# A change to a kernel

A Trainium2 kernel in raw Bass. Each change is traced through the code before it is run; then its result is given, and at the end why.

## The inputs

From the reference program:

~~~python
kernel_name = 'mk_lm_tower_d2_tok_ids768_r4_0a9972'
~~~

The reference program's inputs, by name, type and shape:

~~~text
x: int32 [32, 128]
L0_tok_emb_table: float32 [50257, 192]
L0_tok_ln_gamma: float32 [192]
L0_tok_ln_beta: float32 [192]
L0_attn_w_qkv: float32 [192, 576]
L0_attn_b_qkv: float32 [576]
L0_attn_w_proj: float32 [192, 192]
L0_attn_b_proj: float32 [192]
L0_ffn_Wqk: float32 [192, 384]
L0_ffn_bqk: float32 [384]
L0_ffn_Wv: float32 [3, 192, 64]
L0_ffn_bv: float32 [3, 64]
L0_ffn_conv_w: float32 [64, 1, 3]
L0_ffn_conv_b: float32 [64]
L0_ffn_glob: float32 [4, 64]
L0_ffn_pos_bias: float32 [64, 64]
L0_ffn_Wg1: float32 [192, 32]
L0_ffn_bg1: float32 [32]
L0_ffn_Wg2: float32 [32, 3]
L0_ffn_bg2: float32 [3]
L0_ffn_Wp: float32 [192, 192]
L0_ffn_bp: float32 [192]
L1_attn_ln_w: float32 [192]
L1_attn_w_comp: float32 [192, 128]
L1_attn_w_qkv: float32 [128, 576]
L1_attn_w_reso: float32 [128, 48]
L1_attn_qn_w: float32 [16]
L1_attn_kn_w: float32 [16]
L1_attn_w_outgate: float32 [128, 192]
L1_attn_head_decay: float32 [12]
L1_attn_temperature: float32 [1]
L1_attn_w_proj: float32 [192, 192]
L1_attn_memn_w: float32 [192]
L1_attn_ffn_ln_w: float32 [192]
L1_attn_w1: float32 [192, 512]
L1_attn_w2: float32 [192, 512]
L1_attn_w3: float32 [512, 192]
L1_ffn_ln1_g: float32 [192]
L1_ffn_ln1_b: float32 [192]
L1_ffn_in_proj_w: float32 [576, 192]
L1_ffn_in_proj_b: float32 [576]
L1_ffn_out_proj_w: float32 [192, 192]
L1_ffn_out_proj_b: float32 [192]
L1_ffn_ln2_g: float32 [192]
L1_ffn_ln2_b: float32 [192]
L1_ffn_router_w: float32 [8, 192]
L1_ffn_router_b: float32 [8]
L1_ffn_w1: float32 [8, 192, 768]
L1_ffn_b1: float32 [8, 768]
L1_ffn_w2: float32 [8, 768, 192]
L1_ffn_b2: float32 [8, 192]
~~~

## The kernel

This version passes the check below. Parts that the changes do not touch are left out, as marked.

~~~python
from contextlib import ExitStack
import concourse.bass as bass
import numpy as np
from concourse import mybir
F32 = mybir.dt.float32
BF16 = mybir.dt.bfloat16
I32 = mybir.dt.int32
U32 = mybir.dt.uint32
ALU = mybir.AluOpType
ACT = mybir.ActivationFunctionType
X = mybir.AxisListType.X
RMAX = bass.bass_isa.ReduceOp.max
RADD = bass.bass_isa.ReduceOp.add
P = 128
T = 32
D = 192
# ... lines 17 to 22 left out
TE, HE = 3, 64
LAT, HID = 128, 512
E, FF = 8, 768
FC = FF // P
# ... lines 27 to 30 left out
def per(g, n, k):
    return g * n + k
# ... lines 33 to 45 left out
        return np.eye(P, dtype=np.float32)
# ... lines 47 to 74 left out
def tower(nc, a, out):
    with ExitStack() as ctx:
# ... lines 77 to 80 left out
        bank = [ctx.enter_context(nc.psum_tensor(f"bank{i}", [P, 512], F32)) for i in range(8)]
# ... lines 82 to 426 left out
        def tensor_attn(pe):
# ... lines 428 to 508 left out
            def scores(t):
# ... lines 510 to 512 left out
                for j in range(4):
# ... lines 514 to 516 left out
                    s = slice(32 * j, 32 * j + 32)
# ... lines 518 to 522 left out
            def times_v(t):
# ... lines 524 to 528 left out
                nc.tensor.matmul(ps[:, 0:D], ones_m128[:, :], vq, start=True, stop=False, skip_group_check=True)
                for j in range(4):
                    for k in range(3):
                        head = 4 * k + j
                        mm = nc.tensor.matmul(ps[:, head * DH:(head + 1) * DH], pq[:, (4 * t + j) % 16, k * P:(k + 1) * P],
                                              vq[:, head * DH:(head + 1) * DH], start=False,
                                              stop=(j == 3 and k == 2), skip_group_check=True)
# ... lines 536 to 564 left out
        def scalar_attn(act):
# ... lines 566 to 571 left out
            for g in range(NG):
                for o in range(6):
# ... lines 574 to 577 left out
                    nc.scalar.activation(tq[:, o, :], bank[1 + r % 5][:, :], ACT.Identity, bias=bqk[:, o:o + 1],
# ... lines 579 to 582 left out
            for g in range(NG):
                for u in range(16):
                    act.wait_ge(b_bias, 16 * g + u + 1)
                    for k in range(3):
                        s = bank[u % 4][:, k * P:(k + 1) * P]
                        ins = nc.scalar.activation(s, s, ACT.Exp, bias=nbias[:, u, k:k + 1], scale=col(SS),
# ... lines 589 to 626 left out
        W = Region(R2)
# ... lines 628 to 638 left out
        W = Region(R3)
# ... lines 640 to 646 left out
        WID = D + 2
# ... lines 648 to 662 left out
        loads_f = [
# ... lines 664 to 667 left out
            (fw_p[:, 0, :], AP["L0_ffn_Wp"][0:P, :]), (fw_p[0:HE, 1, :], AP["L0_ffn_Wp"][P:D, :]),
            (fw_p[HE:P, 1, :], AP["L0_ffn_Wp"][P:D, :]),
            (fw_g2, AP["L0_ffn_Wg2"].rearrange("a b -> (a b)").partition_broadcast(P)), (fb_g2, rows("L0_ffn_bg2")),
            (fb_qk[:, 0:1], column("L0_ffn_bqk", 0, P)), (fb_qk[:, 1:2], column("L0_ffn_bqk", D, P)),
            (fb_qk[0:HE, 2:3], column("L0_ffn_bqk", P, HE)), (fb_qk[0:HE, 3:4], column("L0_ffn_bqk", D + P, HE)),
            (fb_qk[HE:P, 2:3], column("L0_ffn_bqk", P, HE)), (fb_qk[HE:P, 3:4], column("L0_ffn_bqk", D + P, HE)),
            (fb_vg[:, 0:D], AP["L0_ffn_bv"].rearrange("e n -> (e n)").partition_broadcast(P)),
            (fb_vg[:, D:VG], rows("L0_ffn_bg1")), (fb_p, rows("L0_ffn_bp")),
            (f_conv[0:HE, :], AP["L0_ffn_conv_w"].rearrange("n a k -> n (a k)")),
            (f_convb[0:HE, :], column("L0_ffn_conv_b", 0, HE)), (f_mask, AP["causal"]),
        ]
        loads_l = [
# ... lines 680 to 684 left out
            (l_fnw[0:HE, 1:2], column("L1_attn_ffn_ln_w", P, HE)), (l_fnw[HE:P, 1:2], column("L1_attn_ffn_ln_w", P, HE)),
# ... lines 686 to 689 left out
        for dst, name in ((lw_1b, "L1_attn_w1"), (lw_2b, "L1_attn_w2")):
            for n in range(2):
                loads_l.append((dst[HE * n:HE * (n + 1), :].rearrange("p (f n) -> p f n", f=2),
# ... lines 693 to 704 left out
        for dst, name in ((x_ln2g, "L1_ffn_ln2_g"), (x_ln2b, "L1_ffn_ln2_b")):
            loads_m += [(dst[:, 0:1], column(name, 0, P)), (dst[0:HE, 1:2], column(name, P, HE)),
                        (dst[HE:P, 1:2], column(name, P, HE))]
# ... lines 708 to 732 left out
        def in_turns(eng, first, second, over=lambda: None):
            with eng.Fori(0, NG) as g:
                alternate(*[first(g, a) for a in streams])
                alternate(*[second(g, a) for a in streams])
                over()
        def in_turns_apart(eng, first, second, over=lambda: None, at_start=lambda: (), at_end=lambda: ()):
            p0, p1 = streams
            alternate(first(0, p0), iter(at_start()))
            over()
            with eng.Fori(0, NG - 1) as g:
                alternate(first(g, p1), second(g, p0))
                alternate(first(g + 1, p0), second(g, p1))
                over()
            alternate(first(NG - 1, p1), second(NG - 1, p0))
            alternate(second(NG - 1, p1), iter(at_end()))
            over()
        def in_turns_routed(eng, first, second, routed, over=lambda: None, at_start=lambda: ()):
            p0, p1 = streams
            alternate(first(0, p0, False), iter(at_start()))
            over()
            alternate(first(0, p1, False), second(0, p0, False))
            alternate(first(1, p0, True), second(0, p1, False))
            over()
            with eng.Fori(1, NG - 1) as g:
                alternate(first(g, p1, True), second(g, p0, True))
                alternate(first(g + 1, p0, True), second(g, p1, True))
                over()
            alternate(first(NG - 1, p1, True), second(NG - 1, p0, True))
# ... lines 761 to 792 left out
        def take_turned(a, b, dst, ready, scale=None, bias=None):
# ... lines 794 to 796 left out
            for c in range(2):
                kw = {} if bias is None else {"bias": bias[0:C, c:c + 1]}
# ... lines 799 to 801 left out
        def turn_doubled(a, src, b, ready):
            for i in range(M):
                w = slice(NM + i * P, NM + (i + 1) * P)
                nc.tensor.transpose(a.bank[b][:, i * P:(i + 1) * P], src[:, i, 0:P], ident[:, :])
                for n in range(2):
                    mm = nc.tensor.matmul(a.bank[b][HE * n:HE * (n + 1), w], src[:, i, P:D], ident[:, :], start=True, stop=True)
# ... lines 808 to 908 left out
        def vector_f_1(v, ch, g, a, f):
# ... lines 910 to 914 left out
            q0 = a.qkT[0:HE, 0, :].rearrange("p (t n) -> p t n", t=M)
            qc = a.qc[0:HE, :].rearrange("p (t n) -> p t n", t=M)
            ch.step(nc.vector.tensor_scalar(qc, q0, f_conv[0:HE, 1:2], f_convb[0:HE, 0:1], ALU.mult, ALU.add))
            ch.step(nc.vector.scalar_tensor_tensor(out=qc[:, :, 1:P], in0=q0[:, :, 0:P - 1], scalar=f_conv[0:HE, 0:1],
                                                   in1=qc[:, :, 1:P], op0=ALU.mult, op1=ALU.add))
            nc.vector.scalar_tensor_tensor(out=qc[:, :, 0:P - 1], in0=q0[:, :, 1:P], scalar=f_conv[0:HE, 2:3],
# ... lines 921 to 934 left out
        def vector_f_2(v, ch, g, a, f):
# ... lines 936 to 949 left out
            for i in range(M):
                v.wait_ge(f.scores, per(g, M, i + 1))
                for b, at in (((0, slice(0, 3, 2)), (1, slice(1, 2))), ((2, slice(0, 1)), (3, slice(1, 3))))[i]:
                    n = 2 if at in (slice(0, 3, 2), slice(1, 3)) else 1
                    ins = nc.vector.scalar_tensor_tensor(
                        out=a.s[:, i, at, :], in0=a.bank[b][:, 0:n * P].rearrange("p (e n) -> p e n", e=n),
                        scalar=HE ** -0.5, in1=f_mask.unsqueeze(1).to_broadcast([P, n, P]), op0=ALU.mult, op1=ALU.add)
# ... lines 957 to 982 left out
        def tensor_f_1(pe, g, a, f):
# ... lines 984 to 986 left out
            product(a, fw_qk, slice(0, P), a.bank[3][:, 0:NM]).then_inc(f.qk_p, 1)
# ... lines 988 to 995 left out
            for o, b in enumerate((P, D + P)):
                for c in range(2):
                    for i in range(M):
                        mm = nc.tensor.matmul(a.bank[1][HE * i:HE * (i + 1), o * P:(o + 1) * P], fw_qk[0:C, c, b:b + HE],
                                              a.xT[0:C, c, i * P:(i + 1) * P], start=(c == 0), stop=(c == 1))
            mm.then_inc(f.qk_p, 1)
            product(a, fw_qk, slice(D, D + P), a.bank[0][:, 0:NM]).then_inc(f.qk_p, 1)
# ... lines 1003 to 1005 left out
            lo, hi = slice(0, HE), slice(HE, P)
            t0, t1 = slice(0, P), slice(P, 2 * P)
# ... lines 1008 to 1015 left out
        def tensor_f_2(pe, g, a, f):
# ... lines 1017 to 1023 left out
            for i in range(M):
                pe.wait_ge(f.turned, per(g, M, i + 1))
                b = a.bank[2 * i + 1]
                for e in range(2):
                    nc.tensor.matmul(b[HE * e:HE * (e + 1), 0:P], a.vv[:, i, e * HE:(e + 1) * HE], a.pt[:, i, e, :], start=True,
                                     stop=True)
                nc.tensor.matmul(b[HE * i:HE * (i + 1), P:2 * P], a.vv[:, i, 2 * HE:D], a.pt[:, i, 2, :], start=True,
                                 stop=True).then_inc(f.y_p, 1)
            for i in range(M):
                half = slice(HE * i, HE * (i + 1))
# ... lines 1034 to 1038 left out
        def scalar_f_1(act, g, a, f):
# ... lines 1040 to 1043 left out
            nc.scalar.activation(a.qkT[:, 0, :], a.bank[3][:, 0:NM], ACT.Identity, bias=fb_qk[:, 0:1]).then_inc(f.qk, 1)
# ... lines 1045 to 1048 left out
            for o in range(2):
                ins = nc.scalar.activation(a.qkT[:, 2 + o, 0:P], a.bank[1][:, o * P:(o + 1) * P], ACT.Identity,
                                           bias=fb_qk[:, 2 + o:3 + o])
            ins.then_inc(f.qk, 1)
            act.wait_ge(f.qk_p, per(g, 3, 3))
            nc.scalar.activation(a.qkT[:, 1, :], a.bank[0][:, 0:NM], ACT.Identity, bias=fb_qk[:, 1:2]).then_inc(f.qk, 1)
        def scalar_f_2(act, g, a, f):
            act.wait_ge(f.gate_in, per(g, 2, 2))
            nc.scalar.activation(a.ge, a.gt, ACT.Exp).then_inc(f.gate_exp, 1)
            for i in range(M):
                act.wait_ge(f.rowmax, per(g, M, i + 1))
                for e in range(TE):
                    s = a.s[:, i, e, :]
                    ins = nc.scalar.activation(s, s, ACT.Exp, bias=a.nm[:, i, e:e + 1], accum_out=a.rsum[:, i, e:e + 1])
# ... lines 1063 to 1068 left out
            for i in range(M):
                act.wait_ge(f.y_p, per(g, M, i + 1))
                half = slice(HE * i, HE * (i + 1))
# ... lines 1072 to 1256 left out
        def vector_l_1(v, ch, g, a, f):
# ... lines 1258 to 1283 left out
            for i in range(M):
                w = slice(384 * i, 384 * i + 384)
# ... lines 1286 to 1291 left out
            for i in range(M):
                v.wait_ge(f.features_exp, per(g, M, i + 1))
                w = slice(384 * i, 384 * i + 384)
# ... lines 1295 to 1357 left out
        def products(pe, g, a, f, i):
# ... lines 1359 to 1362 left out
            for k in range(3):
                for j in range(4):
                    s = slice(32 * j, 32 * j + 32)
# ... lines 1366 to 1381 left out
        def hidden(a, f, p):
            for wa, wb, out in ((lw_1a, lw_1b, slice(0, NM)), (lw_2a, lw_2b, slice(NM, 2 * NM))):
# ... lines 1384 to 1386 left out
                for n in range(2):
                    s = slice(HE * n, HE * (n + 1))
# ... lines 1389 to 1391 left out
        def tensor_l_1(pe, g, a, f):
# ... lines 1393 to 1396 left out
            product(a, lw_comp, slice(0, LAT), a.bank[1][:, 0:NM]).then_inc(f.lat_p, 1)
# ... lines 1398 to 1454 left out
        def scalar_l_1(act, g, a, f):
# ... lines 1456 to 1477 left out
            for i in range(M):
                act.wait_ge(f.features_in, per(g, M, i + 1))
                w = slice(384 * i, 384 * i + 384)
# ... lines 1481 to 1518 left out
        W = Region(R2)
# ... lines 1520 to 1668 left out
        def scores(pe, g, a, f, i, done, turned):
            for k in range(3):
                for j in range(4):
                    sl = slice(32 * j, 32 * j + 32)
# ... lines 1673 to 1676 left out
        def m_features(a, f, n):
            for o in (2 * n, 2 * n + 1):
                mm = product(a, mw_qk, slice(o * P, (o + 1) * P), a.bank[1 + n][:, (o % 2) * NM:(o % 2 + 1) * NM])
# ... lines 1680 to 1756 left out
        def scalar_m_1(act, g, a, f, prev):
            act.wait_ge(f.xT_p, per(g, 1, 1))
            take_turned(a, 0, a.xT, f.xT, scale=m_ln1g, bias=m_ln1b)
            yield
            for n, o in enumerate((4, 5, 0, 1, 2, 3)):
# ... lines 1762 to 1764 left out
                ins = nc.scalar.activation(a.m_qk[:, o, :], a.bank[1 + o // 2][:, (o % 2) * NM:(o % 2 + 1) * NM], ACT.Identity,
                                           bias=mb_qk[:, o:o + 1], **kw)
# ... lines 1767 to 1779 left out
        def scalar_m_2(act, g, a, f, prev):
# ... lines 1781 to 1787 left out
            act.wait_ge(f.T3_p, per(g, 1, 1))
            take_turned(a, 3, a.xT, f.T3, scale=m_ln2g, bias=m_ln2b)
            yield
            act.wait_ge(f.r_lg, per(g, 1, 1))
            nc.scalar.activation(a.r_eg, a.r_lg, ACT.Exp).then_inc(f.r_eg, 1)
        def scalar_routed(act, g, a, f):
            yield
        NR = 2 * P
        NT = NR // P
        NP = T * P // NR
        NX = (2 * T * P + E * (NR - 1)) // NR
        B3 = 3
        assert NX % B3 == 0
        TURNS = NX // B3
        PAIRS = FC // 2
        XR = E * T * P + NR
        xs = nc.dram_tensor("moe_rows_in", (XR, WID), F32).ap()
        acc = nc.dram_tensor("moe_sum", (T * P + NR, D), F32).ap()
        W = Region(R1)
        W0 = Region(R2, R2_used)
        homes = [W0, W, W]
        xw_1a, xw_1b = [h.take(FC * P) for h in homes], [h.take(PAIRS * P) for h in homes]
        xw_2 = [h.take(FC * D).rearrange("p (f n) -> p f n", f=FC) for h in homes]
        x_T, x_in = [chunks2(W.take(2 * NR)) for _ in range(B3)], [h.take(NT * (WID + HE)).rearrange("p (t d) -> p t d", t=NT)
                                                            for h in homes]
        xb_1, xb_2 = [h.take(FC) for h in homes], [h.take(D) for h in homes]
        assert W0.at <= l_at
        W = Region(R3[:, R3_used:])
        x_hid = [W.take(NR) for _ in range(FC)]
        regions = [Region(WK)]
        x_ng, x_end = take(E), take(E)
        x_more, x_steps = take(E * NP).rearrange("p (e n) -> p e n", e=E), take(NP)
        x_which, x_whose = [take(NX * E).rearrange("p (k e) -> p k e", e=E) for _ in range(2)]
        x_ex, x_from, x_row = take(NX), take(NX), take(NX)
        x_exi, x_rowi = take(NX).bitcast(I32), take(NX).bitcast(I32)
        x_y = [take(NT * D).rearrange("p (t d) -> p t d", t=NT) for _ in range(B3)]
        x_z = [take(NT) for _ in range(B3)]
        x_id = [take(NT).bitcast(I32) for _ in range(B3)]
        x_sel_r, x_pos_p, x_read, x_dup, x_turned, x_xT, x_up, x_gelu, x_dn, x_out, x_add, x_end_st, s_zero = [
            sem("x_" + n) for n in ("sel", "pos_p", "read", "dup", "turned", "xT", "up", "gelu", "dn", "out", "add", "end_st",
                                    "zero")]
        x_w, x_x = [[sem(f"x_{n}{b}") for b in range(B3)] for n in ("w", "x")]
        x_sc = [sem(f"x_sc{b}") for b in range(2)]
        def vector_x(v, ch):
            nc.vector.memset(amx[:, :], 0.0).then_inc(x_sel_r, 1)
            v.wait_ge(x_pos_p, 1)
            tot = bank[0][:, 400:400 + E]
            ch.step(nc.vector.tensor_scalar(x_steps, l_cnt[:, 0:NP], NR + 1 / 32, -NR - 3 / 64, ALU.mult, ALU.add))
            ch.step(nc.vector.tensor_tensor(x_more, tot.unsqueeze(2).to_broadcast([P, E, NP]),
                                            x_steps.unsqueeze(1).to_broadcast([P, E, NP]), ALU.is_gt))
            ch.step(nc.vector.tensor_reduce(x_ng, x_more, X, ALU.add))
            ch.step(nc.vector.tensor_copy(x_end, x_ng))
            for e in range(1, E):
                ch.step(nc.vector.tensor_tensor(x_end[:, e:e + 1], x_end[:, e:e + 1], x_end[:, e - 1:e], ALU.add))
            group = l_cnt[:, 0:NX]
            ch.step(nc.vector.tensor_tensor(x_which, group.unsqueeze(2).to_broadcast([P, NX, E]),
                                            x_end.unsqueeze(1).to_broadcast([P, NX, E]), ALU.is_gt))
            ch.step(nc.vector.tensor_reduce(x_ex, x_which, X, ALU.add))
            nc.vector.tensor_scalar(x_from, x_ex, float(E - 1), None, ALU.min)
            ch.step(nc.vector.tensor_tensor(x_whose, x_which, x_ng.unsqueeze(1).to_broadcast([P, NX, E]), ALU.mult))
            nc.vector.tensor_copy(x_exi, x_from)
            ch.step(nc.vector.tensor_reduce(x_row, x_whose, X, ALU.add))
            ch.step(nc.vector.tensor_tensor(x_row, group, x_row, ALU.subtract))
            ch.step(nc.vector.tensor_scalar(x_row, x_row, -1.0, float(NR), ALU.add, ALU.mult))
            ch.step(nc.vector.scalar_tensor_tensor(out=x_row, in0=x_ex, scalar=float(T * P), in1=x_row, op0=ALU.mult, op1=ALU.add))
            ch.step(nc.vector.tensor_scalar(x_row, x_row, float(E * T * P), None, ALU.min))
            nc.vector.tensor_copy(x_rowi, x_row).then_inc(x_read, 1)
            ch.step(nc.vector.memset(amx[:, :], 0.0))
            nc.vector.memset(amx[:, :], 0.0).then_inc(x_out, 1)
            ch.clear()
            def outputs(g, h, first=False):
                if not first:
                    v.wait_ge(x_add, per(g, 32 * B3, 32 * (h - 2)))
                w = lambda t: x_in[h][:, t, 1:2]
                v.wait_ge(x_w[h], per(g, 96, 96))
                for t in range(NT):
                    nc.vector.tensor_scalar(x_y[h][:, t, :], xb_2[h], w(t), None, ALU.mult)
                ch.step(nc.vector.scalar_tensor_tensor(out=x_z[h], in0=x_in[h][:, :, 1], scalar=0.0, in1=r_dump, op0=ALU.is_equal,
                                                       op1=ALU.mult))
                ch.step(nc.vector.tensor_tensor(x_z[h], x_z[h], x_in[h][:, :, 0], ALU.max))
# ... lines 1868 to 1874 stand in the diff
                v.wait_ge(x_x[h], per(g, 16, 16))
                nc.vector.tensor_copy(x_in[h][:, :, WID:WID + HE], x_in[h][:, :, WID - HE:WID]).then_inc(x_dup, 1)
            doubled(0, 0)
            for h in range(B3):
                doubled(*((0, h + 1) if h < B3 - 1 else (1, 0)))
                outputs(0, h, True)
            ch.step(nc.vector.memset(amx[:, :], 0.0))
            ch.clear()
            with v.Fori(1, TURNS - 1) as g:
                for h in range(B3):
                    doubled(*((g, h + 1) if h < B3 - 1 else (g + 1, 0)))
                    outputs(g, h)
                ch.step(nc.vector.memset(amx[:, :], 0.0))
                ch.clear()
            for h in range(B3):
                if h < B3 - 1:
                    doubled(TURNS - 1, h + 1)
                outputs(TURNS - 1, h)
        def pool_x(pool):
            for k in range(NX):
                pool.wait_ge(x_out, k + 2)
                for t in range(NT):
                    pool.indirect_dma_start(out=acc, out_offset=bass.IndirectOffsetOnAxis(
                        ap=x_id[k % B3][:, t:t + 1].bitcast(U32), axis=0), in_=x_y[k % B3][:, t, :], in_offset=None,
                        compute_op=ALU.add).then_inc(x_add, 16)
                pool.wait_ge(x_add, 32 * (k + 1))
        def sync_x(sp):
            def load_weights(g, h):
                e = sp.value_load(x_exi[0:1, bass.ds(g * B3 + h, 1)], min_val=0, max_val=E - 1)
                load_expert(h, bass.ds(e, 1), bass.ds(e * FC, FC))
            def load_expert(h, one, biases):
                w1 = AP["L1_ffn_w1"][one]
                for dst, src in ((xw_1a[h], w1[:, 0:P, :].rearrange("a p n -> p (a n)")),
                                 (xw_1b[h][0:HE], w1[:, P:D, 0:PAIRS * P].rearrange("a p n -> p (a n)")),
                                 (xw_1b[h][HE:P], w1[:, P:D, PAIRS * P:FC * P].rearrange("a p n -> p (a n)")),
                                 (xw_2[h], AP["L1_ffn_w2"][one].rearrange("a (f p) n -> p (a f) n", f=FC)),
                                 (xb_1[h], AP["L1_ffn_b1"][:, biases]),
                                 (xb_2[h], AP["L1_ffn_b2"][one].rearrange("a d -> (a d)").partition_broadcast(P))):
                    sp.dma_start(dst, src, allow_slow_non_contiguous=True).then_inc(x_w[h], 16)
            def load_rows_of(g, h):
                r = sp.value_load(x_rowi[0:1, bass.ds(g * B3 + h, 1)], min_val=0, max_val=E * T * P)
                sp.dma_start(x_in[h][:, :, 0:WID], xs[bass.ds(r, NR), :].rearrange("(t p) d -> p t d", p=P)
                             ).then_inc(x_x[h], 16)
            sp.wait_ge(s_loop, L_ENDS)
            load_expert(0, slice(0, 1), slice(0, FC))
            sp.wait_ge(x_sc[0], 80 * NG)
            sp.wait_ge(x_sc[1], 80 * NG)
            sp.dma_start(x_in[0][:, :, 0:WID], xs[0:NR, :].rearrange("(t p) d -> p t d", p=P)).then_inc(x_x[0], 16)
            sp.wait_ge(x_read, 1)
            for h in range(1, B3):
                load_weights(0, h)
                load_rows_of(0, h)
            with sp.Fori(0, TURNS - 1) as g:
                for h in range(B3):
                    sp.wait_ge(x_out, per(g, B3, h + 2))
                    load_weights(g + 1, h)
                    load_rows_of(g + 1, h)
            sp.wait_ge(x_add, 32 * NX)
# ... lines 1933 to 1938 stand in the diff
            def turn_rows(g, h):
                pe.wait_ge(x_dup, per(g, B3, h + 1))
                for t in range(NT):
                    nc.tensor.transpose(bank[6][:, t * P:(t + 1) * P], x_in[h][:, t, 2:2 + P], ident[:, :])
# ... lines 1943 to 1965 stand in the diff
                if p == 0:
                    pe.wait_ge(x_out, per(g, B3, h + 1))
# ... lines 1968 to 1986 stand in the diff
            with pe.Fori(1, TURNS - 1) as g:
                for h in range(B3):
                    group_of(g, h, True)
            for h in range(B3):
                group_of(TURNS - 1, h, h < B3 - 1)
        def scalar_x(act):
            def take_rows(g, h):
                act.wait_ge(x_turned, per(g, B3, h + 1))
                for c in range(2):
                    ins = nc.scalar.activation(x_T[h][:, c, :], bank[6][:, c * NR:(c + 1) * NR], ACT.Identity,
                                               scale=x_ln2g[:, c:c + 1], bias=x_ln2b[:, c:c + 1])
                ins.then_inc(x_xT, 1)
            def group_of(g, h, more):
                for p in range(PAIRS):
# ... lines 2001 to 2011 stand in the diff
                    group_of(g, h, True)
            for h in range(B3):
                group_of(TURNS - 1, h, h < B3 - 1)
        block = ctx.enter_context(nc.Block())
        @block.sync
        def _(sp):
            load(sp, idl[:, :], AP["x"], s_ids)
            load(sp, ident[:, :], AP["identity"])
            load(sp, pos[:, :], AP["positions"], s_rows)
            load(sp, gam[:, :], rows("L0_tok_ln_gamma"), s_rows)
            load(sp, bet[:, :], rows("L0_tok_ln_beta"), s_rows)
            load(sp, bprojb[:, :], rows("L0_attn_b_proj"))
            load(sp, bvb[:, :], AP["L0_attn_b_qkv"][2 * D:3 * D].partition_broadcast(P))
            load(sp, wv32[0:C], halves("L0_attn_w_qkv")[:, :, 2 * D:3 * D])
            load(sp, wp32[0:C], halves("L0_attn_w_proj"))
            sp.wait_ge(s_wfree, 1)
            for c in range(2):
                for qk in range(2):
                    dst = wq32[0:C, c, 384 * qk:384 * qk + 384].rearrange("p (h s) -> p h s", s=32)[:, :, 0:DH]
                    src = AP["L0_attn_w_qkv"][C * c:C * c + C, D * qk:D * qk + D].rearrange("p (h s) -> p h s", s=DH)
                    load(sp, dst, src)
            for o in range(6):
                for j in range(4):
                    at = D * (o // 3) + DH * (4 * (o % 3) + j)
                    load(sp, bqk[32 * j:32 * j + DH, o:o + 1],
                         AP["L0_attn_b_qkv"][at:at + DH].rearrange("(n a) -> n a", a=1))
            load(sp, wtmp[:, 0, 0:3 * P], AP["select"])
            sync_rest(sp)
        @block.vector
        def _(v):
            ch = Chain(v, c_v)
            nc.vector.memset(wq32, 0.0)
            nc.vector.memset(bqk[:, :], 0.0).then_inc(s_wfree, 1)
            nc.vector.memset(mhalf[:, :], -0.5).then_inc(s_const, 1)
            nc.vector.memset(amax[:, :], 0.0)
            nc.vector.memset(ones_m128[:, :], -SHIFT).then_inc(s_const, 1)
            v.wait_ge(s_ids, 16)
            ch.step(nc.vector.transpose(idt[:, :], idl[:, :]))
            for b in range(4):
                ins = nc.vector.tensor_copy(ids[32 * b:32 * b + 32, :], idt[:, 32 * b:32 * b + 32])
            ins.then_inc(s_idx, 1)
            v.wait_ge(s_rows, 16 * 3)
            for k in range(NG + 2):
                if k < NG:
                    vector_embedded(v, ch, k)
                if k == 2:
                    v.wait_ge(s_load, 16 * n_first)
                    nc.vector.tensor_copy(selb[:, :, :], wtmp[:, 0, 0:3 * P].rearrange("p (k n) -> p k n", k=3))
                    nc.vector.tensor_copy(identb[:, :], ident[:, :]).then_inc(s_const, 1)
                    vector_weight_tops(v, ch)
                if 1 <= k <= NG:
                    vector_normed(v, ch, k - 1)
                if k >= 2:
                    ch.step(vector_topped(v, k - 2))
                if k == 2:
                    vector_weights(v, ch)
            ch.clear()
            vector_attn(v, ch)
        @block.gpsimd
        def _(pool):
            nc.gpsimd.memset(pt, 0.0).then_inc(b_resid, 1)
            nc.gpsimd.memset(zeros[:, :], 0.0).then_inc(s_pad, 1)
            pool.wait_ge(s_idx, 1)
            def gather(t):
                pool.indirect_dma_start(out=resid[:, t * D:(t + 1) * D], out_offset=None,
                                        in_=AP["L0_tok_emb_table"],
                                        in_offset=bass.IndirectOffsetOnAxis(ap=ids[:, t:t + 1].bitcast(U32), axis=0)
                                        ).then_inc(s_gather[t // G % 3], 16)
            for t in range(2 * G):
                gather(t)
            pool.wait_ge(s_const, 1)
            for k in range(NG + 1):
                if k < NG - 2:
                    gather((k + 2) * G)
                    gather((k + 2) * G + 1)
                if k < NG:
                    pool.wait_ge(n1_var, k + 1)
                    nc.gpsimd.tensor_tensor(rs2[:, k % 2, :], ve2[:, k % 2, :], mhalf[:, 0:G], ALU.pow).then_inc(n1_rstd, 1)
                if k < NG - 2:
                    gather((k + 2) * G + 2)
# ... lines 2092 to 2104 left out
        def _(act):
            for g in range(NG):
                act.wait_ge(n2_shift, g + 1)
                for i in range(G):
                    ins = nc.scalar.activation(rows_of(R3, g)[:, i, :], rows_of(resid, g)[:, i, :], ACT.Identity,
                                               bias=shift2[:, g % 2, i:i + 1], scale=rs2[:, 2 + g % 2, i:i + 1])
# ... lines 2111 to 2134 left out
~~~

## The check

Each version is built for the chip and then run in the instruction-level simulator with its race detector on. The run must end, and the outputs must be finite and agree with the reference within bounds. A version can fail by a data race, a semaphore race, a deadlock, NaN or inf, wrong values, a read of memory that it has not written, or a refusal by the build. The simulator fills memory that was never written with NaN and refuses most reads of bytes that still belong to an earlier tile.

## Change 1, to the kernel above

~~~diff
--- before.py
+++ after.py
@@ -1868,7 +1868,7 @@
                 nc.vector.tensor_copy(x_id[h], x_z[h])
                 v.wait_ge(x_dn, per(g, B3, h + 1))
                 for t in range(NT):
-                    ins = nc.vector.scalar_tensor_tensor(out=x_y[h][:, t, :], in0=bank[4 + t][:, 0:D], scalar=w(t),
+                    ins = nc.vector.scalar_tensor_tensor(out=x_y[h][:, t, :], in0=bank[7][:, t * D:(t + 1) * D], scalar=w(t),
                                                          in1=x_y[h][:, t, :], op0=ALU.mult, op1=ALU.add)
                 ins.then_inc(x_out, 1)
             def doubled(g, h):
@@ -1933,6 +1933,8 @@
             flat = lambda x: x.rearrange("r d -> (r d)").rearrange("(p n) -> p n", p=P)
             sp.dma_start(flat(out.rearrange("t p d -> (t p) d")), flat(acc[0:T * P, :])).then_inc(x_end_st, 16)
             sp.wait_ge(x_end_st, 16)
+        def hidden_at(p, n):
+            return bank[2 * p + n][:, 0:NR]
         def tensor_x(pe):
             pe.wait_ge(x_sel_r, 1)
             nc.tensor.matmul(bank[0][:, 400:400 + E], r_ones, r_run, start=True, stop=True).then_inc(x_pos_p, 1)
@@ -1943,23 +1945,19 @@
                     mm = nc.tensor.transpose(bank[6][:, NR + t * P:NR + (t + 1) * P],
                                              x_in[h][:, t, 2 + P:2 + 2 * P], ident[:, :])
                 mm.then_inc(x_turned, 1)
-            def up(g, h, p, first=False):
-                if p == 0:
-                    pe.wait_ge(x_xT, per(g, B3, h + 1))
-                    pe.wait_ge(x_w[h], per(g, 96, 96))
-                    if h > 0 or not first:
-                        pe.wait_ge(x_gelu, per(g, B3 * PAIRS, h * PAIRS))
-                elif p == 2:
-                    pe.wait_ge(x_gelu, per(g, B3 * PAIRS, h * PAIRS + 1))
-                b = (0, 2, 0)[p]
+            def up_rests(g, h, first=False):
+                pe.wait_ge(x_xT, per(g, B3, h + 1))
+                pe.wait_ge(x_w[h], per(g, 96, 96))
+                if h > 0 or not first:
+                    pe.wait_ge(x_gelu, per(g, B3 * PAIRS, h * PAIRS))
+                for p in range(PAIRS):
+                    for n in range(2):
+                        s = slice(HE * n, HE * (n + 1))
+                        nc.tensor.matmul(hidden_at(p, n), xw_1b[h][s, p * P:(p + 1) * P], x_T[h][s, 1, :], start=True, stop=False)
+            def up(h, p):
                 for n in range(2):
                     q = p + PAIRS * n
-                    nc.tensor.matmul(bank[b + n][:, 0:NR], xw_1a[h][:, q * P:(q + 1) * P], x_T[h][:, 0, :], start=True,
-                                     stop=False)
-                for n in range(2):
-                    s = slice(HE * n, HE * (n + 1))
-                    mm = nc.tensor.matmul(bank[b + n][:, 0:NR], xw_1b[h][s, p * P:(p + 1) * P], x_T[h][s, 1, :], start=False,
-                                          stop=True)
+                    mm = nc.tensor.matmul(hidden_at(p, n), xw_1a[h][:, q * P:(q + 1) * P], x_T[h][:, 0, :], start=False, stop=True)
                 mm.then_inc(x_up, 1)
             def down(g, h, p):
                 pe.wait_ge(x_gelu, per(g, B3 * PAIRS, h * PAIRS + p + 1))
@@ -1968,19 +1966,19 @@
                 for n in range(2):
                     f = p + PAIRS * n
                     for t in range(NT):
-                        mm = nc.tensor.matmul(bank[4 + t][:, 0:D], x_hid[f][:, t * P:(t + 1) * P], xw_2[h][:, f, :],
-                                              start=(p == 0 and n == 0), stop=(p == PAIRS - 1 and n == 1))
+                        mm = nc.tensor.matmul(bank[7][:, t * D:(t + 1) * D], x_hid[f][:, t * P:(t + 1) * P], xw_2[h][:, f, :],
+                                              start=(p == 0 and n == 0 and t == 0), stop=(p == PAIRS - 1 and n == 1),
+                                              skip_group_check=True)
                 if p == PAIRS - 1:
                     mm.then_inc(x_dn, 1)
             def group_of(g, h, more, first=False):
-                up(g, h, 0, first)
-                up(g, h, 1)
+                up_rests(g, h, first)
+                for p in range(PAIRS):
+                    up(h, p)
                 if more:
                     turn_rows(*((g, h + 1) if h < B3 - 1 else (g + 1, 0)))
-                down(g, h, 0)
-                up(g, h, 2)
-                down(g, h, 1)
-                down(g, h, 2)
+                for p in range(PAIRS):
+                    down(g, h, p)
             turn_rows(0, 0)
             for h in range(B3):
                 group_of(0, h, True, True)
@@ -2001,11 +1999,10 @@
                     act.wait_ge(x_up, per(g, B3 * PAIRS, h * PAIRS + p + 1))
                     for n in range(2):
                         q = p + PAIRS * n
-                        ins = nc.scalar.activation(x_hid[q], bank[(0, 2, 0)[p] + n][:, 0:NR], ACT.Gelu,
-                                                   bias=xb_1[h][:, q:q + 1])
+                        ins = nc.scalar.activation(x_hid[q], hidden_at(p, n), ACT.Gelu, bias=xb_1[h][:, q:q + 1])
                     ins.then_inc(x_gelu, 1)
-                    if p == 1 and more:
-                        take_rows(*((g, h + 1) if h < B3 - 1 else (g + 1, 0)))
+                if more:
+                    take_rows(*((g, h + 1) if h < B3 - 1 else (g + 1, 0)))
             take_rows(0, 0)
             with act.Fori(0, TURNS - 1) as g:
                 for h in range(B3):
~~~

### Trace

1. The hunks in order.
- `outputs`: the vector read moves from `bank[4 + t][:, 0:D]` to `bank[7][:, t * D:(t + 1) * D]`; waits stay the same.
- New helper `hidden_at(p, n)`: `bank[2 * p + n][:, 0:NR]`.
- `up` splits into `up_rests` (all six K=64 products, `start=True, stop=False`) and `up` (K=128 products, `start=False, stop=True`, one `x_up` each). The `p == 2` wait on `x_gelu` is removed.
- `down` writes bank 7 at `t * D`, with `start` only at p=0, n=0, t=0, and `skip_group_check=True`.
- `group_of` on PE becomes rests, three ups, turned rows, three downs.
- `scalar_x`: Gelu reads `hidden_at(p, n)`; `take_rows` moves after the third Gelu pair.

2. Shapes and banks. PAIRS = 6 // 2 = 3, NR = 256, NT = 2. `hidden_at` gives banks 0,1 for p=0, banks 2,3 for p=1 and banks 4,5 for p=2. Each output is 256 fp32 columns, 1024 bytes of the 2048. Bank 6 holds the transposes, 512 columns. Bank 7 holds columns 0:192 and 192:384, ending at byte 1536. No two uses share a bank within the group, and no matmul output crosses a bank. The second vector operand starts at byte 768, a multiple of 4. The vector instruction has one PSUM tensor input, which is allowed.

3. Is the accumulation in banks 0..5 right? For p=1, n=1 the rest is `xw_1b[h][64:128, 128:256]` by `x_T[h][64:128, 1, :]` into bank 3 with start. It clears that bank's bits and sets those of columns 0:256. `up(h, 1)` then adds `xw_1a` columns of q=4. The upper half of `xw_1b` was loaded from columns `PAIRS * P:FC * P`, so its slice p=1 is q=4. The pair matches, and each of the six banks gets one start and one stop. The starts of the other groups hit other banks and clear nothing here. Only the order of the two summands changes.

4. Do the row tiles collide? The K=64 products alternate between row tile 0 (banks 0, 2, 4) and row tile 64 (banks 1, 3, 5). No bank is written from both tiles. The later K=128 products use every row, so each overlaps the rows its predecessor used, and PSUM writes land in issue order as the Trainium skill's PSUM page states. The hazard it names, two different row tiles of one tiling mode into one bank, does not arise.

5. Is the missing start at t=1 in bank 7 a fault? First write: p=0, n=0, t=0, start, clears the bits of the whole 2 KiB bank over all four quadrants (M=128), then sets columns 0:192. Next: t=1, no start, columns 192:384 have clear bits, so it overwrites. Then n=1, t=0 finds set bits and adds; the same holds through p=2. Had t=1 also used start, it would have cleared t=0's bits; the `t == 0` term prevents that. This is the "first matmul issued in that bank" idiom with disjoint columns. Closed, for every group, because start recurs at p=0 each time.

6. Bank 7 between groups. Let k = 3g+h. `down(g, h, 0)` waits `x_out >= k + 1`. The memset in `vector_x` gives 1, and each earlier `outputs` gives one on its t=1 instruction. For k=0 the wait is 1, for k=4 it is 5, meaning outputs 0..3 are done. Both reads of group k-1 precede that increment in the strict FIFO of VectorE. The reader waits `x_dn >= k + 1`, incremented on the last matmul of p=2, n=1, t=1; matmuls complete in order. So the single bank is never written and read together.

7. Banks 0..5 between groups. `up_rests` waits `x_gelu >= 9g + 3h`. At k=0 `first` skips it; at k=1 it waits 3, at k=3 (g=1, h=0) it waits 9, at the last turn 9(TURNS-1)+3h. Gelu increments once per pair, three per group, so all six banks of the previous group have been read. Is the removed `p == 2` wait needed? It guarded reuse of banks 0,1 inside a group; p=2 now has banks 4,5. Within the group ScalarE reads banks 0,1 after `x_up` reaches 3k+1 while PE may write banks 2..5, all different banks.

8. First use of banks 4, 5 and 7 after the previous phase. Bank 4 used to be first written after `x_out >= 1`; now `up_rests(0, 0, True)` has no such wait. Could an earlier reader be unordered? It waits `x_xT >= 1`, incremented by ScalarE after `x_turned >= 1`, which PE raises after `x_dup >= 1`. `x_dup` is raised by `doubled(0, 0)`, issued after the memset that raises `x_out` and many stepped vector operations. So both ScalarE's and VectorE's earlier work precede it. Bank 7 additionally waits `x_out >= 1` and `x_gelu >= 1`. The reader `tot = bank[0][:, 400:400 + E]` is also before `x_dup`, so the start in bank 0 cannot disturb it.

9. `x_hid`, which has six slots and is reused each group. Gelu of group k+1, p=0 waits `x_up >= 3(k+1)+1`. PE issues that up after all three downs of group k, and completes matmuls in order, so every `x_hid` read is over. Within a group, `down(g, h, p)` waits `x_gelu >= 3k + p + 1`, covering slots p and p+3.

10. Bank 6 and `x_T`. `turn_rows(k+1)` writes bank 6 after `up_rests(k)` waited `x_xT >= k + 1`, so `take_rows(k)` has read it. `take_rows(k+1)` writes `x_T` of another slot; the slot's last PE reader was group k-2, and `x_turned` k+2 follows it in PE order. `x_xT` k+2 is what the next `up_rests` waits for.

11. Does the new order deadlock? PE in group k: rests and ups need earlier Gelus, `x_xT >= k + 1` and the weights' `x_w[h]`; `turn_rows(k+1)` needs `x_dup >= k + 2`. VectorE issues `doubled(k+1)` before `outputs(k)`, after `outputs(k-1)`, whose `x_dn` PE has already raised. The row load of group k+1 waits for `x_out` of group k-2, already possible. ScalarE does three Gelus, needing three `x_up` that PE raised before turning, then `take_rows(k+1)`; PE's downs need those Gelus and `x_out >= k + 1`, from `outputs(k-1)`. For the last group, `more` is False on both engines. No cycle.

12. Weights. `load_weights(g+1, h)` waits `x_out >= 3g + h + 2`, the output of group k, after `x_dn`. That follows all reads of `xw_1a`, `xw_1b`, `xw_2` and the Gelu's `xb_1`. The moved K=64 products still wait `x_w[h] >= 96(g+1)` only if per is read as `per(g, 96, 96) = 96g + 96`, which it is.

13. Weighing. No access was found without an order, and no accumulation loses a summand. The riskiest new access is the pair of interleaved sums in bank 7; `start=(p == 0 and n == 0 and t == 0)` with `pe.wait_ge(x_out, per(g, B3, h + 1))` closes it. `skip_group_check=True` is the form already used for shared banks in `times_v`. The forecast is that the version passes.

Verdict before the run: it passes the check (chance of passing: 94 in 100).

### Result

The version passed the check. It also gave the right result on a Trainium2 chip.

## Why change 1 passed

A near version failed with a data race:

~~~text
PsumBankConflict: PSUM bank conflict (core 0): Activation READ(bank0) and the earlier PE WRITE(bank0) both use PSUM bank 0, partitions 0-31, and nothing orders them: the earlier instruction is PE instruction #6590 and engine Activation is only synchronized with PE instructions through #6587.
Prior Instruction I-9787 :  PE Matmult out=[dt.float32@bank0_set+256:[[512, 128], [1, 256]]] in=[dt.float32@R1_set+4608:[[12288, 128], [1, 256]], dt.float32@R2_set+2124:[[9216, 128], [1, 128]]] start_tensor_calc=False stop_tensor_calc=True tile_size=(128, 128) tile_position=(0, 0) 
[cut]
~~~

From that version to this one:

~~~diff
--- before.py
+++ after.py
@@ -1869,5 +1869,5 @@
                 v.wait_ge(x_dn, per(g, B3, h + 1))
                 for t in range(NT):
-                    ins = nc.vector.scalar_tensor_tensor(out=x_y[h][:, t, :], in0=bank[4 + t][:, 0:D], scalar=w(t),
+                    ins = nc.vector.scalar_tensor_tensor(out=x_y[h][:, t, :], in0=bank[7][:, t * D:(t + 1) * D], scalar=w(t),
                                                          in1=x_y[h][:, t, :], op0=ALU.mult, op1=ALU.add)
                 ins.then_inc(x_out, 1)
@@ -1935,5 +1935,5 @@
             sp.wait_ge(x_end_st, 16)
         def hidden_at(p, n):
-            return bank[(0, 2, 0)[p] + n][:, (0, 0, NR)[p]:(NR, NR, 2 * NR)[p]]
+            return bank[2 * p + n][:, 0:NR]
         def tensor_x(pe):
             pe.wait_ge(x_sel_r, 1)
@@ -1954,11 +1954,9 @@
                     for n in range(2):
                         s = slice(HE * n, HE * (n + 1))
-                        nc.tensor.matmul(hidden_at(p, n), xw_1b[h][s, p * P:(p + 1) * P], x_T[h][s, 1, :], start=(p != 1),
-                                         stop=False, skip_group_check=True)
+                        nc.tensor.matmul(hidden_at(p, n), xw_1b[h][s, p * P:(p + 1) * P], x_T[h][s, 1, :], start=True, stop=False)
             def up(h, p):
                 for n in range(2):
                     q = p + PAIRS * n
-                    mm = nc.tensor.matmul(hidden_at(p, n), xw_1a[h][:, q * P:(q + 1) * P], x_T[h][:, 0, :], start=False,
-                                          stop=True, skip_group_check=True)
+                    mm = nc.tensor.matmul(hidden_at(p, n), xw_1a[h][:, q * P:(q + 1) * P], x_T[h][:, 0, :], start=False, stop=True)
                 mm.then_inc(x_up, 1)
             def down(g, h, p):
@@ -1969,6 +1967,7 @@
                     f = p + PAIRS * n
                     for t in range(NT):
-                        mm = nc.tensor.matmul(bank[4 + t][:, 0:D], x_hid[f][:, t * P:(t + 1) * P], xw_2[h][:, f, :],
-                                              start=(p == 0 and n == 0), stop=(p == PAIRS - 1 and n == 1))
+                        mm = nc.tensor.matmul(bank[7][:, t * D:(t + 1) * D], x_hid[f][:, t * P:(t + 1) * P], xw_2[h][:, f, :],
+                                              start=(p == 0 and n == 0 and t == 0), stop=(p == PAIRS - 1 and n == 1),
+                                              skip_group_check=True)
                 if p == PAIRS - 1:
                     mm.then_inc(x_dn, 1)
~~~

`up` now issues all three p in a row with no wait on `x_gelu` between them, so p=2 may write while ScalarE still reads p=0. The line that keeps this right is `return bank[2 * p + n][:, 0:NR]`: p=2 lies in banks 4 and 5, and p=0 in banks 0 and 1.

The near version put p=2 at columns 256:512 of banks 0 and 1. The message names a PE write at `bank0_set+256` with K=128, which fits `up(h, 2)`, n=0. The unordered ScalarE read is likely the Gelu of p=0, n=0. If the PE numbers count successive products, #6587 is p=0, n=1, which carries `x_up`, and #6590 is p=2, n=0. Disjoint columns do not help: the message and the PSUM skill page both guard by bank and quadrant.

Banks 4 and 5 are free because `down` and its vector read moved to bank 7. There `start=(p == 0 and n == 0 and t == 0)` keeps one clear for two sums, as the PSUM page's has_written rule requires.

By that rule the near version's `start=(p != 1)` was a second fault: the start at p=2 clears the bits of p=0's rest in bank 0, so `up` overwrites it, and p=1 in bank 2 has no start. The new `start=True` in separate banks removes both.

The trace in hindsight. The forecast was right. Step 7 decided it: it asked whether the removed `p == 2` wait was needed and closed the doubt with p=2 in banks 4 and 5; steps 2 and 5 support it with the bank map and the single start in bank 7. Recounted: six hidden banks, bank 7 ending at byte 1536, `x_gelu` waits 3 and 9 at k=1 and k=3, `x_out` wait 5 at k=4, and 6 * 16 = 96 for `x_w` all hold. The simulator pass agrees with steps 6 to 11 on order and deadlock; the separate chip run gave the right result, which agrees with the sums in steps 3 and 5.

To carry over. When a wait between a PSUM reader and a later matmul is removed, compare the banks and quadrants of every product that can now run ahead with those still being read, not the columns. Where sums share a bank, also check which `start` clears whose bits.
